# A change to a kernel

A Trainium2 kernel in raw Bass. Each change is traced through the code before it is run; then its result is given, and at the end why.

## The inputs

The reference program's inputs, by name, type and shape:

~~~text
x: float32 [8, 100, 512]
ctx_1024: float32 [8, 722, 512]
mask_BxS2_bk0: bool [8, 722]
g_xattn: float32 [2]
g_ffn: float32 [2]
L0_xattn_ln_x_g: float32 [512]
L0_xattn_ln_x_b: float32 [512]
L0_xattn_ln_l_g: float32 [512]
L0_xattn_ln_l_b: float32 [512]
L0_xattn_Wq: float32 [512, 1024]
L0_xattn_Wkv: float32 [512, 2048]
L0_xattn_Wout: float32 [1024, 512]
L0_xattn_ln_o_g: float32 [512]
L0_xattn_ln_o_b: float32 [512]
L0_ffn_router_w: float32 [512, 4]
L0_ffn_router_b: float32 [4]
L0_ffn_w1: float32 [4, 512, 2048]
L0_ffn_w3: float32 [4, 512, 2048]
L0_ffn_w2: float32 [4, 2048, 512]
L1_xattn_Wq: float32 [512, 512]
L1_xattn_bq: float32 [512]
L1_xattn_Wk: float32 [512, 512]
L1_xattn_bk: float32 [512]
L1_xattn_Wv: float32 [512, 512]
L1_xattn_bv: float32 [512]
L1_xattn_Wo: float32 [512, 512]
L1_xattn_bo: float32 [512]
L1_ffn_Wg: float32 [8, 512]
L1_ffn_W1: float32 [8, 1024, 512]
L1_ffn_W2: float32 [8, 1024, 512]
L1_ffn_W3: float32 [8, 512, 1024]
~~~

## The kernel

This version passes the check below. Parts that the changes do not touch are left out, as marked.

~~~python
import concourse.bass as bass
from concourse import mybir
from contextlib import ExitStack, contextmanager
F32 = mybir.dt.float32
F32R = mybir.dt.float32r
U8 = mybir.dt.uint8
ALU = mybir.AluOpType
ACT = mybir.ActivationFunctionType
AX = mybir.AxisListType
class Chain:
    def __init__(self, eng, sem):
        self.eng, self.sem, self.base, self.n = eng, sem, 1, 0
# ... lines 13 to 24 left out
class RoutingAhead:
    def __init__(self, nc, name, ctx, x_shape, router_t, bias, logits):
        B, M, D = x_shape
        P = 128
        KD, E = D // P, router_t.shape[1]
        self.router_t, self.bias, self.experts = router_t, bias, E
        self.loads = 1 if bias is None else 2
        self.loaded, self.stored = (nc.alloc_semaphore(f"{name}_ahead_{n}") for n in ("loaded", "stored"))
        self.logits = logits[:, 0:B * E].rearrange("p (b e) -> p b e", e=E)
        self.r_t = ctx.enter_context(nc.sbuf_tensor(f"{name}_ahead_r_t", [P, KD, E], F32))
        if bias is not None:
            self.r_bias = ctx.enter_context(nc.sbuf_tensor(f"{name}_ahead_r_bias", [P, E], F32))
        self.xn_dram = nc.dram_tensor(f"{name}_xn", [B * M, D], F32, kind="Internal").ap()
    def load(self, eng):
        E = self.experts
        eng.dma_start(self.r_t[:, :, :], self.router_t.rearrange("(k p) e -> p k e", p=128), allow_slow_non_contiguous=True).then_inc(self.loaded, 16)
        if self.bias is not None:
            eng.dma_start(self.r_bias[:, :], self.bias.rearrange("(a e) -> a e", a=1).to_broadcast([128, E])).then_inc(self.loaded, 16)
def perceiver_attention(nc, ctx_rows, x_in, keep_mask, ln_x_g, ln_x_b, ln_l_g, ln_l_b, wq, wkv, wout,
                        ln_o_g, ln_o_b, gate, x_out, ahead):
    B, M, D = x_in.shape
    N = ctx_rows.shape[1]
    P = 128
    HD = 64
# ... lines 49 to 51 left out
    KD = D // P
    KEYS = N + M
    CT = (N + P - 1) // P
# ... lines 55 to 57 left out
    KT = (KEYS + P - 1) // P
    END = KT - 1
# ... lines 60 to 64 left out
    BANK = 512
# ... lines 66 to 72 left out
    QP = PAIRS // 2
    HM = HB * M
    with ExitStack() as ctx:
        def sb(name, shape, dt=F32, where=ctx):
            return where.enter_context(nc.sbuf_tensor("a_" + name, shape, dt))
        def ps(name, shape):
            return ctx.enter_context(nc.psum_tensor("a_" + name, shape, F32))
        def sem(name):
            return nc.alloc_semaphore("a_" + name)
# ... lines 82 to 89 left out
        rows = sb("rows", [P, CT, D])
# ... lines 91 to 108 left out
        probs_t = sb("probs_t", [P, 2, KT * M])
# ... lines 110 to 197 left out
        y_ready = sem("y_ready")
# ... lines 199 to 245 left out
        for part in range(2):
# ... lines 247 to 275 left out
        def wait_read(eng, *keys):
            for bank in range(2):
                uses = [kv_use[key] for key in keys if kv_use[key] % 2 == bank]
                if uses:
                    eng.wait_ge(kv_free[bank], max(uses) // 2 + 1)
# ... lines 281 to 286 left out
        def _(sp):
            def load_rows(b):
                full = P * (CT - 1)
                sp.dma_start(rows[:, 0:CT - 1, :], ctx_rows[b, 0:full, :].rearrange("(t p) d -> p t d", p=P)).then_inc(rows_loaded, 16)
                sp.dma_start(rows[0:CROWS[-1], CT - 1, :], ctx_rows[b, full:N, :]).then_inc(rows_loaded, 16)
# ... lines 292 to 300 left out
            def load_weights(n):
                k, half = n % KD, n // KD
                sp.dma_start(stage[k], wkv[P * k:P * k + P, INNER * half:INNER * half + INNER]).then_inc(w_loaded[n], 16)
# ... lines 304 to 306 left out
            def store_normal(b):
                sp.wait_ge(xn_done, b + 1)
                sp.dma_start(ahead.xn_dram[M * b:M * b + M, :], normal_of(b)).then_inc(ahead.stored, 16)
            for h in range(2):
                sp.dma_start(lat[0:M, HB * h:HB * h + HB, :], x_in[HB * h:HB * h + HB].rearrange("b p d -> p b d")).then_inc(l_loaded[h], 16)
# ... lines 312 to 324 left out
            sp.dma_start(res[0:M, :], x_in[0, :, :]).then_inc(res_loaded, 16)
# ... lines 326 to 348 left out
            for b in range(B):
# ... lines 350 to 355 left out
                sp.dma_start(v_sb[0:HD, :, END, :], vt_dram[b // 2 * 2:b // 2 * 2 + 2, first:first + HD, :].rearrange("u p d -> p u d")).then_inc(vt_loaded, 16)
# ... lines 357 to 361 left out
                if b:
                    sp.wait_ge(x_done, b)
                    sp.dma_start(x_out[b - 1, :, :], tail[0:M, :]).then_inc(x_stored, 16)
                    sp.dma_start(res[0:M, :], x_in[b, :, :]).then_inc(res_loaded, 16)
# ... lines 366 to 376 left out
            sp.wait_ge(ahead.stored, 16 * B)
        @block.gpsimd
        def _(pool):
            pool.sem_inc(pool_chain, 1)
# ... lines 381 to 410 left out
        def _(act):
# ... lines 412 to 417 left out
            def prepare(p, t):
# ... lines 419 to 423 left out
                nc.scalar.activation(kvin_hi[p % 2][:, :, c:c + n], src, ACT.Copy).then_inc(in_hi_done, 1)
# ... lines 425 to 431 left out
            def values(i, v):
                half, t = divmod(v, END)
# ... lines 434 to 439 left out
                nc.scalar.activation(v_sb[0:n, half, t, :], kv_bank("v", i, v)[0:n, 0:HALF], ACT.Copy).then_inc(kv_sem("v", i, v), 1)
            def tail_values(u):
                act.wait_ge(v_ready, u + 1)
                nc.scalar.activation(wout_sb[:, u, :], kv_bank("tail", u), ACT.Copy).then_inc(kv_sem("tail", u), 1)
            def keys(n, part):
                c, w = PART[part]
                act.wait_ge(k_ready, 2 * n + part + 1)
                if n:
                    act.wait_ge(s_ready, 2 * n)
                nc.scalar.activation(k_hi[:, c:c + w], kv_bank("k", n, part)[:, 0:w], ACT.Copy).then_inc(k_hi_done, 1)
            def move_t(n, x):
# ... lines 451 to 454 left out
                nc.scalar.activation(probs_t[:, x, M * a:M * b], t_ps[:, 0:M * (b - a)], ACT.Copy).then_inc(ta_done, 1)
            def move_next(b):
# ... lines 457 to 459 left out
                nc.scalar.activation(xn_t[:, :, :], turn_bank(b).rearrange("p (k q) -> p k q", q=P)[:, :, 0:M], ACT.Copy).then_inc(turn_sem(b), 1)
# ... lines 461 to 464 left out
            def weights(n):
# ... lines 466 to 468 left out
                nc.scalar.activation((wk_hi, wv_hi)[n // KD][:, n % KD, :], stage[n % KD], ACT.Copy).then_inc(w_hi_done, 1)
            def high_latents(h):
                for k in range(KD):
                    act.wait_ge(lat_t_done, KD * h + k + 1)
                    nc.scalar.activation(lt_hi[:, k, HM * h:HM * h + HM], lat_t[:, k, HM * h:HM * h + HM], ACT.Copy).then_inc(lt_hi_done, 1)
# ... lines 474 to 531 left out
        def _(pe):
# ... lines 533 to 557 left out
            def values(i, v):
                half, t = divmod(v, END)
# ... lines 560 to 571 left out
            def tail_values(u):
                pair, half = divmod(u, 2)
# ... lines 574 to 579 left out
            def keys(n, part, ks):
# ... lines 581 to 583 left out
                if ks[0] == 0:
                    if hp == 0:
                        wait_read(pe, *(("in", i, t) for t in range(NEED[part])))
                        if part:
                            pe.wait_ge(lt_loaded, 32 * (i + 1) + 32 * ((i + 1) // 2))
                    wait_kv("k", n, part)
# ... lines 590 to 619 left out
            def attend(n):
                i, hp = divmod(n, PAIRS)
                half = hp // QP
                pe.wait_ge(ta_done, 2 * n + 2)
                pe.wait_ge(tb_done, 2 * n + 2)
                if hp % QP == 0:
                    wait_read(pe, *(("v", i, END * half + t) for t in range(END)))
# ... lines 627 to 634 left out
            def finish(i):
# ... lines 636 to 640 left out
                ins.then_inc(y_ready, 1)
# ... lines 642 to 650 left out
            def route_next(b):
                if b == 0:
                    pe.wait_ge(ahead.loaded, 16 * ahead.loads)
# ... lines 654 to 664 left out
            def finish_last(*ks):
# ... lines 666 to 670 left out
                if ks[-1] == PAIRS - 1:
                    ins.then_inc(y_ready, 1)
# ... lines 673 to 743 left out
        def _(dve):
            dve.sem_inc(chain, 1)
# ... lines 746 to 783 left out
            def keys(n, part):
                c, w = PART[part]
                dve.wait_ge(k_hi_done, 2 * n + part + 1)
                nc.vector.tensor_tensor(k_lo[:, c:c + w], kv_bank("k", n, part)[:, 0:w], k_hi[:, c:c + w].bitcast(F32),
                                        ALU.subtract).then_inc(kv_sem("k", n, part), 1)
# ... lines 789 to 798 left out
            def move_t(n, x):
# ... lines 800 to 803 left out
                nc.vector.tensor_copy(probs_t[:, x, M * a:M * b], t_ps[:, 0:M * (b - a)]).then_inc(tb_done, 1)
            def move_o(n):
                i, hp = divmod(n, PAIRS)
                dve.wait_ge(o_ready, n + 1)
                if i:
                    dve.wait_ge(y_ready, i)
                nc.vector.tensor_copy(out_t[:, hp, :], o_ps[:, 0:M]).then_inc(o_free, 1)
            def project(i):
                dve.wait_ge(y_ready, i + 1)
                if i:
                    dve.wait_ge(xt_ready, i)
                    dve.wait_ge(ahead.stored, 16 * i)
# ... lines 816 to 823 left out
            def finish(i):
                y = y_bank(i) if i == B - 1 else tail
                own.link(nc.vector.scalar_tensor_tensor(tail[0:M, :], y[0:M, :], mean_var[0:M, OUT, 0:1], gain_o[0:M, :], ALU.subtract, ALU.mult))
                if i == B - 1:
                    dve.sem_inc(kv_sem("y", i), 1)
# ... lines 829 to 841 left out
            def keep_logits(b):
                dve.wait_ge(routed, b + 1)
                if b == 0:
                    dve.wait_ge(ahead.loaded, 16 * ahead.loads)
                nc.vector.tensor_tensor(ahead.logits[0:M, b, :], route_bank(b)[0:M, 0:ahead.experts], ahead.r_bias[0:M, :], ALU.add).then_inc(route_sem(b), 1)
            def weights(n):
# ... lines 848 to 965 left out
TOP = 2
# ... lines 967 to 971 left out
PARTS = (slice(0, 96), slice(96, 100))
class ExpertTensors:
    def __init__(self, nc, name, ctx, B, tokens, D, E, core, last):
        P = 128
        KD, FG = D // P, HIDDEN // E
        def sb(n, shape, dt=F32, where=ctx):
            return where.enter_context(nc.sbuf_tensor(f"{name}_{n}", shape, dt))
        self.wab_hi = sb("wab_hi", [P, E, KD, 2 * FG], F32R)
        with ExitStack() as early:
            self.wab_raw = sb("wab_raw", [P, E, KD, 2 * FG], where=early)
        self.wab_lo = sb("wab_lo", [P, E, KD, 2 * FG], F32R)
        with ExitStack() as front:
            self.scratch = sb("scratch", [P, 5200], where=front)
            self.at_row = sb("at_row", [P, B * TOP, P], F32R, where=front)
            self.in_slot = sb("in_slot", [P, B * TOP, 2, slots(tokens, E)], F32R, where=front)
        self.y_got = self.x_res = None
        if last:
            with ExitStack() as back:
                self.y_got = sb("y_got", [P, B, TOP, D], where=back)
                self.x_res = sb("x_res", [P, B, D], where=back)
        self.x_hi = sb("x_hi", [P, core, KD, P], F32R)
        self.x_lo = sb("x_lo", [P, core, KD, P], F32R)
def gated_experts(nc, name, x_in, routing, pieces, gate, gates, y_pairs, x_out, core, tensors=None, ahead=None, handed=None):
    B, M, D = x_in.shape
    P = 128
    T = B * M
    PAD = B // 2
    KD = D // P
    E = routing.experts
    FG = HIDDEN // E
    FC = FG // P
    G = pieces.shape[0]
# ... lines 1004 to 1006 left out
    SLOTS = slots(T, E)
    CORE, TAIL = core, SLOTS - core
    RING = 4
    BANK = 512
# ... lines 1011 to 1014 left out
    PAIR = 2
# ... lines 1016 to 1018 left out
    with ExitStack() as ctx:
        def sb(n, shape, dt=F32, where=ctx):
            return where.enter_context(nc.sbuf_tensor(f"{name}_{n}", shape, dt))
        def sem(n):
            return nc.alloc_semaphore(f"{name}_{n}")
        if tensors is None:
            tensors = ExpertTensors(nc, name, ctx, B, T, D, E, core, x_out is not None)
# ... lines 1026 to 1043 left out
        def cut(*dims):
# ... lines 1045 to 1052 left out
            return piece
        chosen = cut(B, E)
        sums = [cut(PAD + B, E) for _ in range(4)]
        pos = cut(B, E)
        above, equal = (cut(B, E, E) for _ in range(2))
        before, starts_of = (cut(E, E) for _ in range(2))
# ... lines 1059 to 1062 left out
        slot_at = cut(SLOTS + 1)
        token = cut(1)
        unused_at = cut(SLOTS)
        token_of = cut(B)
        pair_of = cut(B, TOP)
        reached = cut(B * TOP, SLOTS + 1)
        filled = cut(E, TILES)
        count, start, end = cut(E), cut(E), cut(E)
        passed = cut(SLOTS, E)
        expert_f = cut(SLOTS)
        banks = ctx.enter_context(nc.psum_tensor(f"{name}_banks", [P, 8, BANK], F32))
        H, HT_T, Y = 0, 2, 4
        POS, CONST = 0, 7
        EARLY = 6
# ... lines 1077 to 1083 stand in the diff
        const_done = sem("const_done")
        tanh_done = sem("tanh_done")
        iota_ready = sem("iota_ready")
        shift_done = sem("shift_done")
        exp_done = sem("exp_done")
        chosen_done = sem("chosen_done")
# ... lines 1090 to 1099 left out
        raw_loaded = [both(f"raw_loaded{n}") for n in range(RING)]
# ... lines 1101 to 1103 left out
        h_ready, s_done, h_done, t_ready = both("h_ready"), both("s_done"), both("h_done"), both("t_ready")
        hi_done, lo_done, y_ready, add_done = both("hi_done"), both("lo_done"), both("y_ready"), both("add_done")
        block = ctx.enter_context(nc.Block())
        H0, LO0, ADD0, LOW0 = 2, 2, 4, 1
        SIZE = (CORE, TAIL)
# ... lines 1109 to 1118 left out
        def wait_low(eng, q, g, c):
            eng.wait_ge((wlo_pool, wlo_dve)[by_dve(g, c)][q], LOW0 + low_count[g, c])
# ... lines 1121 to 1133 left out
        def wait_raw(eng, q, n):
            if q == 0 and n < DIRECT:
                eng.wait_ge(direct_loaded[n // 2], 16)
            elif in_place(n):
                g, c = divmod(n, PIECES)
                eng.wait_ge(place_loaded[(c - NEAR) // PAIR][q], 16 * g)
            else:
                turn, slot = divmod(ringed[q].index(n), RING)
                eng.wait_ge(raw_loaded[slot][q], 16 * (turn + 1))
# ... lines 1143 to 1156 left out
        def _(sp):
            for n in range(0, DIRECT, 2):
                sp.dma_start(y_acc[:, n:n + 2, :], pieces[0, n:n + 2, :, :].rearrange("c p d -> p c d")).then_inc(direct_loaded[n // 2], 16)
            def load(q, n):
                g, c = divmod(n, PIECES)
                if in_place(n):
                    if c == NEAR:
                        sp.wait_ge(h_ready[q], SIZE[q] * g)
                    if (c - NEAR) % PAIR == 0:
                        to = tensors.wab_raw[:, :, :, :].rearrange("p e k f -> p (e k f)")[:, BANK * c:BANK * (c + PAIR)].rearrange("p (c d) -> p c d", d=D)
                        sp.dma_start(to, pieces[g, c:c + PAIR, :, :].rearrange("c p d -> p c d")).then_inc(place_loaded[(c - NEAR) // PAIR][q], 16)
                    return
                slot = ringed[q].index(n)
                if slot >= RING:
                    wait_low(sp, q, *divmod(ringed[q][slot - RING], PIECES))
# ... lines 1172 to 1174 left out
                sp.dma_start(raw[:, slot % RING, :], pieces[g, c, :, :]).then_inc(raw_loaded[slot % RING][q], 16)
            sp.dma_start(tanh_g[:, :], gate.to_broadcast([P, 1])).then_inc(c_loaded, 16)
            def load_again():
                if x_out is not None:
                    sp.dma_start(x_res[0:M, :, :], x_in.rearrange("b p d -> p b d")).then_inc(x_again, 16)
            for n in range(DIRECT, G * PIECES):
                load(0, n)
            sp.wait_ge(expert_done, 2)
            used = sp.value_load(expert[0:1, SLOTS:SLOTS + 1], min_val=0, max_val=SLOTS)
            with sp.If(used > CORE):
                for n in range(G * PIECES):
# ... lines 1186 to 1198 stand in the diff
            rows = y_pairs[1:1 + TOP * T, :].rearrange("(b m k) d -> m b (k d)", m=M, k=TOP)
            for b in range(B):
                for p in PARTS:
                    sp.dma_start(of_tokens(y_got[p, b:b + 1, :, :]), rows[p, b:b + 1, :]).then_inc(y_loaded[b], 16)
            stores = 0
            for b in range(B):
# ... lines 1205 to 1210 left out
        def _(pool):
            for q in range(2):
                pool.sem_inc(wlo_pool[q], LOW0)
# ... lines 1214 to 1221 left out
            for n in range(4):
                nc.gpsimd.memset(sums[n][:, 0:PAD, :], 0.0).then_inc(const_done, 1)
# ... lines 1224 to 1235 left out
            def gather_rows(q):
                for s in range(SIZE[q]):
# ... lines 1238 to 1242 left out
                    if q == 0 and s + 1 == min(AHEAD, CORE):
                        pool.sem_inc(gathered, 1)
            def scatter_sums(q):
                for s in range(SIZE[q]):
                    n = FIRST[q] + s
                    pool.wait_ge(add_done[q], ADD0 + SIZE[q] * (G - 1) + s + 1)
                    nc.gpsimd.indirect_dma_start(y_pairs[:, :], bass.IndirectOffsetOnAxis(ap=rows_at[:, 1, n:n + 1], axis=0),
                                                 y_acc[:, s, :], None).then_inc(y_scattered, 16)
            pool.wait_ge(rows_done, 1)
            gather_rows(0)
            pool.wait_ge(expert_done, 2)
            used = pool.value_load(expert[0:1, SLOTS:SLOTS + 1], min_val=0, max_val=SLOTS)
            low_weights(0, 0, G * PIECES)
            scatter_sums(0)
            with pool.If(used > CORE):
                pool.wait_ge(y_scattered, 16 * CORE)
# ... lines 1259 to 1264 stand in the diff
                n = PIECES * g + c
                wait_raw(act, q, n)
                nc.scalar.activation(split_dst(wab_hi, wy_hi, c), raw_of(q, n), ACT.Copy).then_inc(whi_done[q], 1)
            def split_inner(q, g):
                act.wait_ge(h_ready[q], SIZE[q] * g)
                for c in range(LAST):
                    split(q, g, c)
            def move_tokens(q, s):
                act.wait_ge(st_ready[q], s + 1)
                nc.scalar.activation(x_hi[:, s, :, :], token_bank(s).rearrange("p (k q) -> p k q", q=P), ACT.Copy).then_inc(xhi_done[q], 1)
            def high_hidden(q, g, s):
                act.wait_ge(t_ready[q], SIZE[q] * g + s + 1)
                nc.scalar.activation(ht_hi[:, s, :, :], banks[:, HT_T + s % 2, 0:FG].rearrange("p (f t) -> p f t", t=P),
                                     ACT.Copy).then_inc(hi_done[q], 1)
            def group(q, g, turning):
                for s in range(SIZE[q]):
                    n = SIZE[q] * g + s
                    act.wait_ge(h_ready[q], n + 1)
                    if n >= 2:
                        act.wait_ge(t_ready[q], n - 1)
                    nc.scalar.activation(h_sb[:, s % 2, :], banks[:, H + s % 2, 0:FG], ACT.Silu).then_inc(s_done[q], 1)
# ... lines 1286 to 1289 left out
                    for c in last_pieces(q, g, s):
                        if g:
                            act.wait_ge(y_ready[q], SIZE[q] * g)
# ... lines 1293 to 1303 left out
            used = act.value_load(expert[0:1, SLOTS:SLOTS + 1], min_val=0, max_val=SLOTS)
            move_tokens(0, 0)
            move_tokens(0, 1)
            for g in range(G):
                group(0, g, g == 0)
                if g + 1 < G:
                    split_inner(0, g + 1)
            with act.If(used > CORE):
                act.wait_ge(add_done[0], ADD0 + CORE * G)
                for c in range(LAST):
                    split(1, 0, c)
                for s in range(TAIL):
                    move_tokens(1, s)
                for g in range(G):
# ... lines 1318 to 1325 stand in the diff
            nc.tensor.matmul(banks[:, CONST, 0:P], ones, earlier, start=True, stop=True)
            nc.tensor.matmul(banks[:, CONST, P:P + 1], earlier, ones[:, 0:1], start=True, stop=True).then_inc(iota_ready, 1)
            pe.wait_ge(chosen_done, 1)
            flat = "p b e -> p (b e)"
            nc.tensor.matmul(banks[:, POS, B * E:2 * B * E], ones[0:M, :], chosen[0:M, :, :].rearrange(flat), start=True, stop=True).then_inc(count_ready, 1)
            nc.tensor.matmul(banks[0:M, POS, 0:B * E], earlier[0:M, 0:M], chosen[0:M, :, :].rearrange(flat), start=True, stop=True).then_inc(count_ready, 1)
# ... lines 1332 to 1337 left out
            for i in range(B * TOP):
                if i % B == 0:
                    pe.wait_ge(at_row_done, i // B + 1)
                ins = nc.tensor.matmul(banks[:, CONST, 0:2 * SLOTS], at_row[0:M, i, :], in_slot[0:M, i, :, :].rearrange("p t s -> p (t s)"),
                                       start=(i == 0), stop=(i == B * TOP - 1))
            ins.then_inc(rows_ready, 1)
            slot_expert += [expert_of(s) for s in range(EARLY, CORE)]
# ... lines 1345 to 1352 left out
            def hidden(q, g, s, e):
# ... lines 1354 to 1357 left out
                ins.then_inc(h_ready[q], 1)
# ... lines 1359 to 1364 left out
            def project(q, g, s, e):
# ... lines 1366 to 1370 left out
                ins.then_inc(y_ready[q], 1)
            def first_group(q, turning, experts):
                size = SIZE[q]
# ... lines 1374 to 1391 left out
            def other_groups(q, experts):
                size = SIZE[q]
# ... lines 1394 to 1425 left out
            with pe.If(used > CORE):
                pe.wait_ge(add_done[0], ADD0 + CORE * G)
                for s in range(TAIL):
                    turn_tokens(1, s)
                pe.wait_ge(xlo_done[1], TAIL)
# ... lines 1431 to 1434 left out
        def _(dve):
            dve.sem_inc(chain, 1)
            for q in range(2):
                dve.sem_inc(h_done[q], H0)
                dve.sem_inc(lo_done[q], LO0)
                dve.sem_inc(add_done[q], ADD0)
                dve.sem_inc(wlo_dve[q], LOW0)
# ... lines 1442 to 1479 left out
            nc.vector.tensor_scalar(expert[:, 0:SLOTS], expert_f[0:1, :], float(E - 1), None, ALU.min).then_inc(expert_done, 1)
# ... lines 1481 to 1512 left out
            nc.vector.tensor_copy(rows_at[:, 0, :], banks[:, CONST, 0:SLOTS]).then_inc(rows_done, 1)
# ... lines 1514 to 1516 left out
            nc.vector.tensor_copy(expert[:, SLOTS:SLOTS + 1], end[0:1, E - 1:E]).then_inc(expert_done, 1)
# ... lines 1518 to 1525 left out
            def add(q, g, s):
                n = SIZE[q] * g + s
                dve.wait_ge(y_ready[q], n + 1)
                if g == 0:
                    nc.vector.tensor_copy(y_acc[:, s, :], banks[:, Y + s % 4, :]).then_inc(add_done[q], 1)
                else:
                    dve.wait_ge(add_done[q], ADD0 + n - SIZE[q] + 1)
                    nc.vector.tensor_tensor(y_acc[:, s, :], y_acc[:, s, :], banks[:, Y + s % 4, :], ALU.add).then_inc(add_done[q], 1)
            def group(q, g, turning):
                size = SIZE[q]
                for s in range(size):
                    n = size * g + s
                    dve.wait_ge(s_done[q], n + 1)
                    nc.vector.tensor_tensor(h_sb[:, s % 2, :], h_sb[:, s % 2, :], banks[:, H + s % 2, FG:2 * FG], ALU.mult).then_inc(h_done[q], 1)
# ... lines 1540 to 1569 left out
            used = dve.value_load(expert[0:1, SLOTS:SLOTS + 1], min_val=0, max_val=SLOTS)
            for g in range(G):
                group(0, g, g == 0)
            with dve.If(used > CORE):
                dve.wait_ge(add_done[0], ADD0 + CORE * G)
                for c in range(LAST):
                    split(1, 0, c)
                for s in range(TAIL):
                    low_tokens(1, s)
                for g in range(G):
                    group(1, g, False)
            if x_out is None:
# ... lines 1582 to 1587 left out
                                                         ALU.mult, ALU.add)
                    if k == 0:
                        own.link(ins)
                ins.then_inc(x_done, 1)
class ContextAhead:
    def __init__(self, nc, ctx, over, tokens, ctx_pieces, wk_t, wv_t):
# ... lines 1594 to 1642 stand in the diff
def strided_attention(nc, x_in, y_pairs, gates, ahead, sums, wq_t, bias_qkv, wo_t, bo, gate, x_out, routing):
    B, M, D = x_in.shape
    P = 128
    H = 16
    HD = D // H
    KD = D // P
    QH = P // HD
    HH = H // 2
    T = B * M
    HT = T // 2
    HB = B // 2
    BJ = ahead.width // QH
    J = BJ // B
    BANK = 512
    RING = sums.RING
    EPS = 1e-5
    SCALE = HD ** -0.5
    with ExitStack() as ctx:
        def sb(n, shape, dt=F32, where=ctx):
            return where.enter_context(nc.sbuf_tensor("g_" + n, shape, dt))
        def sem(n):
            return nc.alloc_semaphore("g_" + n)
        with ExitStack() as early:
            first_lo = sb("first_lo", [P, RING, TOP, D], F32R, where=early)
        sb("sums", [P, (RING * TOP + B) * D])
        y_got, x_mid, sums_of, x_loaded, y_loaded = sums.y_got, sums.x_mid, sums.of, sums.x_loaded, sums.y_loaded
        with ExitStack() as early:
            wo_raw, _, wq_raw = (sb(n, [P, KD, D], where=early) for n in ("wo_raw", "between", "wq_raw"))
        wo_lo, wo_hi = (sb(n, [P, KD, D], F32R) for n in ("wo_lo", "wo_hi"))
        wq_lo, wq_hi = (sb(n, [P, KD, D], F32R) for n in ("wq_lo", "wq_hi"))
        k_bd = sb("k_bd", [P, KD, B, QH * J])
        v_t = sb("v_t", [P, KD, BJ])
# ... lines 1675 to 1681 left out
        ident = sb("ident", [P, P])
        stats = sb("stats", [P, B, 6])
        mean_var = sb("mean_var", [P, B, 2])
        std = sb("std", [P, B])
        rstd = sb("rstd", [P, B])
        xn_hi, xn_lo = ahead.xn_hi, ahead.xn_lo
# ... lines 1688 to 1696 stand in the diff
        next_t = [room[b // fits][:, KD * M * (b % fits):KD * M * (b % fits + 1)].rearrange("p (k q) -> p k q", q=M) for b in range(B)]
        v_nat = y_got[:, :, :, :].rearrange("p u k d -> p (u k) d")
        banks = ctx.enter_context(nc.psum_tensor("g_banks", [P, 8, BANK], F32))
        S, VN, TP, O, Y = 0, 4, 4, 6, 7
        c_loaded = sem("c_loaded")
        bias_loaded = sem("bias_loaded")
# ... lines 1703 to 1732 left out
        t_done = sem("t_done")
# ... lines 1734 to 1755 left out
        def fill_bank(*key):
            return banks[:, bank_use[key] % 4, :]
        def fill_free(*key):
            return bank_free[bank_use[key] % 4]
        def s_banks(n):
            return banks[0:M, S + 2 * (n % 2):S + 2 * (n % 2) + 2, :]
        block = ctx.enter_context(nc.Block())
# ... lines 1763 to 1768 stand in the diff
            ahead.load_piece(sp, 2)
            ahead.load_piece(sp, 3)
            sp.wait_ge(mid_done, B)
            sp.dma_start(wo_raw[:, :, :], wo_t).then_inc(wo_loaded, 16)
            sp.dma_start(tanh_g[:, :], gate.to_broadcast([P, 1])).then_inc(c_loaded, 16)
            sp.dma_start(bo_b[0:M, :], bo.rearrange("(a n) -> a n", a=1).to_broadcast([M, D])).then_inc(c_loaded, 16)
# ... lines 1775 to 1779 left out
            for b in range(B):
                sp.wait_ge(x_done, b + 1)
                sp.dma_start(x_out[b, :, :], x_mid[0:M, b, :]).then_inc(x_stored, 16)
# ... lines 1783 to 1790 left out
        def _(pool):
# ... lines 1792 to 1798 left out
            for b in range(B):
                pool.wait_ge(norm_done, b + 1)
                nc.gpsimd.tensor_tensor(x_mid[0:M, b, :], x_mid[0:M, b, :], bo_b[0:M, :], ALU.add).then_inc(base_done, 1)
        @block.scalar
        def _(act):
            act.wait_ge(bias_loaded, 16)
            nc.scalar.activation(q_bias[:, :], bias[:, 0, :], ACT.Copy, scale=SCALE).then_inc(q_bias_done, 1)
# ... lines 1806 to 1812 left out
            def move_values(c):
                act.wait_ge(kv_ready, 2 * c + 2)
                nc.scalar.activation(v_t[:, c, :], fill_bank("v", c)[:, 0:BJ], ACT.Identity, bias=bias[:, 2, c:c + 1]).then_inc(fill_free("v", c), 1)
# ... lines 1816 to 1819 left out
            def move_tokens(b):
                act.wait_ge(xt_ready, b + 1)
                nc.scalar.activation(xn_hi[:, :, M * b:M * b + M], fill_bank("x", b).rearrange("p (k q) -> p k q", q=P)[:, :, 0:M],
                                     ACT.Copy).then_inc(xhi_done, 1)
# ... lines 1824 to 1832 left out
            for k in range(KD):
                nc.scalar.activation(wq_hi[:, k, :], wq_raw[:, k, :], ACT.Copy).then_inc(wq_hi_done, 1)
# ... lines 1835 to 1852 left out
            def element(b):
                act.wait_ge(vn_ready, b + 1)
                if b == 0:
                    act.wait_ge(mid_done, B)
                nc.scalar.activation(v_nat[0:J, b, :], banks[0:J, VN + b % 4, :], ACT.Copy).then_inc(vn_done, 1)
            def exponent(n):
                act.wait_ge(sub_done, n + 1)
                nc.scalar.activation(probs[0:M, n % 2, :], probs[0:M, n % 2, :], ACT.Exp).then_inc(exp_done, 1)
            def move_t(n, r):
# ... lines 1862 to 1868 stand in the diff
                nc.scalar.activation(std[0:M, b], mean_var[0:M, b, 1], ACT.Sqrt, bias=eps[0:M, :]).then_inc(next_std, 1)
            def move_next(b):
                act.wait_ge(next_turned, b + 1)
                nc.scalar.activation(next_t[b], banks[:, b % 3, :].rearrange("p (k q) -> p k q", q=P)[:, :, 0:M], ACT.Copy).then_inc(next_moved, 1)
            for b in range(B):
                element(b)
# ... lines 1875 to 1877 left out
            for k in range(KD):
                nc.scalar.activation(wo_hi[:, k, :], wo_raw[:, k, :], ACT.Copy).then_inc(wo_hi_done, 1)
            act.wait_ge(c_loaded, 32)
            nc.scalar.activation(tanh_g[:, :], tanh_g[:, :], ACT.Tanh).then_inc(tanh_done, 1)
            for n in range(B):
# ... lines 1883 to 1887 left out
                nc.scalar.activation(xn_hi[:, :, M * n:M * n + M], banks[:, O, 0:KD * M].rearrange("p (k q) -> p k q", q=M),
                                     ACT.Copy).then_inc(ohi_done, 1)
# ... lines 1890 to 1898 left out
            for b in GROUPS[2]:
                move_next(b)
        @block.tensor
        def _(pe):
            pe.wait_ge(ahead.w_loaded, 32)
            def wait_bank(*key):
# ... lines 1905 to 1918 stand in the diff
                wait_bank("x", b)
                for k in range(KD):
                    ins = nc.tensor.transpose(fill_bank("x", b)[:, P * k:P * k + M], x_norm[b // HB][0:M, b % HB, P * k:P * k + P], ident[0:M, 0:M])
                ins.then_inc(xt_ready, 1)
            def queries(n):
                h, m = divmod(n, KD)
                wait_bank("q", n)
                t = slice(HT * h, HT * h + HT)
                c = slice(P * m, P * m + P)
                for k in range(KD):
                    ins = three(nc, fill_bank("q", n)[:, 0:HT], wq_hi[:, k, c], wq_lo[:, k, c], xn_hi[:, k, t], xn_lo[:, k, t] if h else first_lo[:, k, :],
                                k == 0, k == KD - 1)
                ins.then_inc(q_ready, 1)
            def half(h):
# ... lines 1933 to 1938 left out
            for b in range(HB):
                tokens(b)
# ... lines 1941 to 1948 left out
            def element(b):
                if b >= 4:
                    pe.wait_ge(vn_done, b - 3)
                for c in range(KD):
                    ins = nc.tensor.transpose(banks[0:J, VN + b % 4, P * c:P * c + P], v_t[:, c, J * b:J * b + J], ident[:, :])
                ins.then_inc(vn_ready, 1)
            def scores(n):
                if n >= 2:
                    pe.wait_ge(sub_done, n - 1)
                for c in range(KD):
                    at = QH * J * (c % 2)
                    ins = nc.tensor.matmul(s_banks(n)[:, c // 2, at:at + QH * J], q_t[n // HB][c][:, M * (n % HB):M * (n % HB) + M], k_bd[:, c, n, :], start=True, stop=True)
                ins.then_inc(s_ready, 1)
            def transposes(n, r):
                if 4 * n + r >= 2:
                    pe.wait_ge(t_done, 4 * n + r - 1)
                for x in range(4):
                    h = 4 * r + x
                    ins = nc.tensor.transpose(banks[0:J, TP + r % 2, M * x:M * x + M], probs[0:M, n % 2, J * h:J * h + J], ident[0:M, 0:M])
                ins.then_inc(t_ready, 1)
            def attend(n):
                pe.wait_ge(t_done, 4 * n + 4)
                if n:
# ... lines 1972 to 1978 stand in the diff
                pe.wait_ge(olo_done, n + 1)
                if n:
                    pe.wait_ge(x_done, n)
                else:
                    pe.wait_ge(wo_lo_done, KD)
                t = slice(M * n, M * n + M)
                for k in range(KD):
                    ins = three(nc, banks[0:M, Y, :], xn_hi[:, k, t], xn_lo[:, k, t], wo_hi[:, k, :], wo_lo[:, k, :], k == 0, k == KD - 1)
                ins.then_inc(out_ready, 1)
            def turn_next(b):
# ... lines 1989 to 1992 left out
                for k in range(KD):
                    ins = nc.tensor.transpose(banks[:, b % 3, P * k:P * k + M], x_next[b // HB][0:M, b % HB, P * k:P * k + P], ident[0:M, 0:M])
                ins.then_inc(next_turned, 1)
            def route_next(b):
# ... lines 1997 to 1999 left out
                E = routing.experts
                for k in range(KD):
                    ins = nc.tensor.matmul(banks[0:M, ROUTED, E * b:E * b + E], next_t[b][:, k, :], routing.r_t[:, k, :], start=(k == 0), stop=(k == KD - 1))
# ... lines 2003 to 2035 left out
        def _(dve):
            dve.sem_inc(chain, 1)
            own = Chain(dve, chain)
            def combine(b):
                if b % RING == 0:
                    dve.wait_ge(x_loaded[b // RING], 32)
# ... lines 2042 to 2045 left out
                dve.sem_inc(mid_done, 1)
# ... lines 2047 to 2058 left out
            def low_tokens(b):
                dve.wait_ge(xhi_done, b + 1)
                t = slice(M * b, M * b + M)
                nc.vector.tensor_tensor(xn_lo[:, :, t] if b >= HB else first_lo[:, :, t], fill_bank("x", b).rearrange("p (k q) -> p k q", q=P)[:, :, 0:M],
                                        xn_hi[:, :, t].bitcast(F32), ALU.subtract).then_inc(fill_free("x", b), 1)
# ... lines 2064 to 2082 left out
            def rows(t, n):
                return t[0:M, n % 2, :, :].unsqueeze(3).to_broadcast([M, 2, HH, J])
            def lower(n):
# ... lines 2086 to 2090 left out
                nc.vector.tensor_tensor(probs[0:M, n % 2, :].rearrange("p (r h j) -> p r h j", h=HH, j=J), s, rows(s_max, n), ALU.subtract).then_inc(sub_done, 1)
            def divide(n):
# ... lines 2093 to 2097 left out
                nc.vector.tensor_tensor(p, p, rows(s_sum, n), ALU.mult).then_inc(p_done, 1)
# ... lines 2099 to 2148 left out
            nc.vector.tensor_copy(routing.logits[0:M, :, :], banks[0:M, ROUTED, 0:B * routing.experts].rearrange("p (b e) -> p b e", e=routing.experts))
def flamingo_layers(nc, x, ctx_1024, mask_BxS2_bk0, g_xattn, g_ffn,
# ... lines 2151 to 2154 left out
    B, M, D = x.shape
    P = 128
    x1, x3 = (nc.dram_tensor(f"x_after_{n}", x.shape, F32, kind="Internal").ap() for n in (1, 3))
    y1, y2 = (nc.dram_tensor(f"y_{n}", [1 + TOP * B * M + P * slots(B * M, w.shape[1]), D], F32, kind="Internal").ap()
              for n, w in enumerate((f_router_w, m_wg_t)))
    with ExitStack() as ctx:
        logits = ctx.enter_context(nc.sbuf_tensor("logits", [P, B * m_wg_t.shape[1]], F32))
        route1 = RoutingAhead(nc, "f", ctx, x.shape, f_router_w, f_router_b, logits)
        route2 = RoutingAhead(nc, "m", ctx, x.shape, m_wg_t, None, logits)
        gates = ctx.enter_context(nc.sbuf_tensor("gates", [P, B, TOP], F32))
        with nc.cleanup_on_exit():
            perceiver_attention(nc, ctx_1024, x, mask_BxS2_bk0, a_ln_x_g, a_ln_x_b, a_ln_l_g, a_ln_l_b, a_wq, a_wkv, a_wout,
                                a_ln_o_g, a_ln_o_b, g_xattn[0:1], x1, route1)
        least = -(-B * M * TOP // P)
        even = m_wg_t.shape[1] * -(-B * M * TOP // m_wg_t.shape[1] // P)
        with nc.cleanup_on_exit(), ExitStack() as held:
            with ExitStack() as early:
# ... lines 2172 to 2178 stand in the diff
        with nc.cleanup_on_exit():
            gated_experts(nc, "m", x3, route2, m_pieces, g_ffn[1:2], gates, y2, out, even)
_INS = ["x_rolled", "ctx_1024", "mask_BxS2_bk0", "g_xattn", "g_ffn",
        "L0_xattn_ln_x_g", "L0_xattn_ln_x_b", "L0_xattn_ln_l_g", "L0_xattn_ln_l_b", "L0_xattn_Wq", "L0_xattn_Wkv",
        "L0_xattn_Wout", "L0_xattn_ln_o_g", "L0_xattn_ln_o_b",
        "L0_ffn_router_w", "L0_ffn_router_b",
        "g_wq_t", "g_wk_t", "g_wv_t", "g_wo_t", "g_bias_qkv", "L1_xattn_bo", "g_ctx",
        "m_wg_t", "f_pieces", "m_pieces"]
def weight_pieces(np, w_a, w_b, w_y):
    E, D, F = w_a.shape
    P = 128
    KD, FG = D // P, HIDDEN // E
    G, FC = F // FG, FG // P
    ab = np.stack([np.asarray(w).reshape(E, KD, P, G, FG) for w in (w_a, w_b)], axis=4)
    ab = ab.transpose(3, 2, 0, 1, 4, 5).reshape(G, P, -1, D).transpose(0, 2, 1, 3)
    y = np.asarray(w_y).reshape(E, G, FC, P, D).transpose(1, 0, 2, 3, 4).reshape(G, E * FC, P, D)
    return np.ascontiguousarray(np.concatenate([ab, y], axis=1))
def context_pieces(np, rows, heads, together):
    B, N, D = rows.shape
    P = 128
    J, C = N // heads, heads // together
    a = rows[:, 0:J * heads, :].reshape(B, J, C, together, D // P, P)
    return np.ascontiguousarray(a.transpose(2, 4, 5, 3, 0, 1).reshape(C, D // P, P, together * B * J))
def kernel(**inputs):
# ... lines 2203 to 2218 left out
    for name in _INS:
        a = _np.ascontiguousarray(inputs[name])
        arrays[name] = a
        args.append(nc.dram_tensor(name, a.shape, _mybir.dt.from_np(a.dtype), kind="ExternalInput").ap())
    args.append(nc.dram_tensor("out", inputs["x"].shape, F32, kind="ExternalOutput").ap())
# ... lines 2224 to 2226 left out
~~~

## The check

Each version is built for the chip and then run in the instruction-level simulator with its race detector on. The run must end, and the outputs must be finite and agree with the reference within bounds. A version can fail by a data race, a semaphore race, a deadlock, NaN or inf, wrong values, a read of memory that it has not written, or a refusal by the build. The simulator fills memory that was never written with NaN and refuses most reads of bytes that still belong to an earlier tile.

## Change 1, to the kernel above

~~~diff
--- before.py
+++ after.py
@@ -1077,7 +1077,7 @@
         direct_loaded = [sem(f"direct_loaded{n}") for n in range((DIRECT + 1) // 2)]
         c_loaded = sem("c_loaded")
         rows_loaded = [sem(f"rows_loaded{n}") for n in range(SLOTS)]
-        y_scattered = sem("y_scattered")
+        y_scattered = sem("y_scattered") if handed is None else handed.scattered
         y_loaded = [sem(f"y_loaded{b}") for b in range(B)]
         x_again = sem("x_again")
         x_stored = sem("x_stored")
@@ -1186,13 +1186,35 @@
                     load(1, n)
                 sp.wait_ge(h_ready[1], TAIL * G)
                 load_again()
-                sp.wait_ge(y_scattered, 16 * SLOTS)
+                if ahead is not None:
+                    ahead.load_keys(sp)
+                    ahead.load_values(sp)
+                    ahead.load_piece(sp, 0)
+                    sp.wait_ge(y_ready[1], TAIL * G)
+                    handed.load_stream(sp)
+                else:
+                    sp.wait_ge(y_scattered, 16 * SLOTS)
             with sp.Else():
-                sp.wait_ge(h_ready[0], CORE * G)
-                load_again()
-                sp.wait_ge(y_scattered, 16 * CORE)
+                if ahead is not None:
+                    done = CORE * (G - 1)
+                    sp.wait_ge(h_ready[0], done + 4)
+                    ahead.load_keys(sp)
+                    ahead.load_part(sp, 0, 0)
+                    sp.wait_ge(h_ready[0], done + 6)
+                    ahead.load_part(sp, 0, 1)
+                    sp.wait_ge(h_ready[0], done + 8)
+                    ahead.load_values(sp)
+                    sp.wait_ge(h_ready[0], done + 9)
+                    ahead.load_part(sp, 0, 2)
+                    sp.wait_ge(h_ready[0], done + 12)
+                    ahead.load_part(sp, 0, 3)
+                    sp.wait_ge(y_ready[0], CORE * G)
+                    handed.load_stream(sp)
+                else:
+                    sp.wait_ge(h_ready[0], CORE * G)
+                    load_again()
+                    sp.wait_ge(y_scattered, 16 * CORE)
             if x_out is None:
-                handed.load_half(sp, 0)
                 return
             def of_tokens(t):
                 return t.rearrange("p b k d -> p b (k d)")
@@ -1259,6 +1281,9 @@
                 gather_rows(1)
                 low_weights(1, 0, G * PIECES)
                 scatter_sums(1)
+                pool.wait_ge(y_scattered, 16 * SLOTS)
+            if handed is not None:
+                pool.sem_inc(handed.tail_done, 1)
         @block.scalar
         def _(act):
             def split(q, g, c):
@@ -1318,8 +1343,6 @@
                     group(1, g, False)
                     if g + 1 < G:
                         split_inner(1, g + 1)
-            if ahead is not None:
-                ahead.start(act)
         @block.tensor
         def _(pe):
             pe.wait_ge(const_done, 5)
@@ -1594,49 +1617,75 @@
         self.ctx_pieces, self.wk_t, self.wv_t = ctx_pieces, wk_t, wv_t
         KD, P, self.width = ctx_pieces.shape[1:]
         W = wk_t.shape[2]
+        PIECE = KD * self.width
         def sb(n, shape, dt=F32, where=ctx):
             return where.enter_context(nc.sbuf_tensor("ahead_" + n, shape, dt))
-        w, self.pieces, self.rest, xn = [], [], [], []
-        for c, tensor in enumerate(over):
-            room = KD * self.width + (KD * W if c < 2 else 0)
-            size = 1
-            for d in tensor.shape[1:]:
-                size *= d
-            if c < 2:
-                w.append(sb(("wk", "wv")[c], [P, KD, W]))
-                with ExitStack() as early:
-                    xn.append(sb(("xn_hi", "xn_lo")[c], [P, KD, tokens], F32R, where=early))
-            self.pieces.append(sb(f"piece{c}", [P, KD, self.width]))
-            self.rest.append(sb(f"rest{c}", [P, size - room]))
-        self.wk, self.wv = w
-        self.xn_hi, self.xn_lo = xn
-        self.flat = [t[:, :, :].rearrange("p k n -> p (k n)") for t in self.pieces]
+        def area(tensors):
+            size = 0
+            for tensor in tensors:
+                n = 1
+                for d in tensor.shape[1:]:
+                    n *= d
+                size += n
+            return size
+        weights, rows = area(over[0:2]), area(over[2:4])
+        whole = []
+        with ExitStack() as early:
+            self.xn_hi = sb("xn_hi", [P, KD, tokens], F32R, where=early)
+        whole.append(sb("piece1", [P, PIECE]))
+        with ExitStack() as early:
+            self.xn_lo = sb("xn_lo", [P, KD, tokens], F32R, where=early)
+        whole.append(sb("piece2", [P, PIECE]))
+        last = [sb("piece3_end", [P, PIECE // 2])]
+        self.rest_w = sb("rest_w", [P, weights - 2 * PIECE - PIECE // 2])
+        self.wk, self.wv = (sb(n, [P, KD, W]) for n in ("wk", "wv"))
+        last.insert(0, sb("piece3", [P, PIECE // 2]))
+        sb("between", [P, rows // 2 - 2 * KD * W - PIECE // 2])
+        whole.insert(0, sb("piece0", [P, PIECE]))
+        self.rest_x = sb("rest_x", [P, rows // 2 - PIECE])
+        self.flat, self.last = [t[:, :] for t in whole], [t[:, :] for t in last]
         self.w_loaded = nc.alloc_semaphore("ahead_w_loaded")
+        self.PARTS = (KD, 1, 1, 2)
         self.piece_loaded = [nc.alloc_semaphore(f"ahead_piece_loaded{c}") for c in range(4)]
-    def start(self, eng):
+    def piece(self, c, k):
+        half = self.ctx_pieces.shape[1] // 2
+        t, k = (self.flat[c], k) if c < 3 else (self.last[k // half], k % half)
+        return t[:, self.width * k:self.width * k + self.width]
+    def load_keys(self, eng):
         eng.dma_start(self.wk[:, :, :], self.wk_t).then_inc(self.w_loaded, 16)
+    def load_values(self, eng):
         eng.dma_start(self.wv[:, :, :], self.wv_t).then_inc(self.w_loaded, 16)
-        self.load_piece(eng, 0)
+    def load_part(self, eng, c, part):
+        KD = self.ctx_pieces.shape[1]
+        n = KD // self.PARTS[c]
+        to = self.flat[c][:, n * self.width * part:n * self.width * (part + 1)] if c < 3 else self.last[part]
+        eng.dma_start(to.rearrange("p (k n) -> p k n", n=self.width),
+                      self.ctx_pieces[c, n * part:n * part + n].rearrange("k p n -> p k n")).then_inc(self.piece_loaded[c], 16)
     def load_piece(self, eng, c):
-        eng.dma_start(self.pieces[c][:, :, :], self.ctx_pieces[c].rearrange("k p n -> p k n")).then_inc(self.piece_loaded[c], 16)
+        for part in range(self.PARTS[c]):
+            self.load_part(eng, c, part)
 class SumsAhead:
     RING = 4
-    def __init__(self, nc, ctx, x_in, y_pairs):
+    def __init__(self, nc, ctx, x_in, y_pairs, core):
         B, M, D = x_in.shape
         P = 128
-        self.x_in, self.y_pairs, self.M = x_in, y_pairs, M
+        self.core, self.x_in, self.y_pairs, self.M = core, x_in, y_pairs, M
         self.y_got = ctx.enter_context(nc.sbuf_tensor("sums_y_got", [P, self.RING, TOP, D], F32))
         self.x_mid = ctx.enter_context(nc.sbuf_tensor("sums_x_mid", [P, B, D], F32))
         self.y_more = ctx.enter_context(nc.sbuf_tensor("sums_y_more", [P, B - self.RING, TOP, D], F32))
         self.x_loaded = [nc.alloc_semaphore(f"sums_x_loaded{h}") for h in range(2)]
         self.y_loaded = [nc.alloc_semaphore(f"sums_y_loaded{b}") for b in range(B)]
+        self.scattered, self.tail_done = (nc.alloc_semaphore("sums_" + n) for n in ("scattered", "tail_done"))
     def of(self, b):
         return self.y_got[0:self.M, b, :, :] if b < self.RING else self.y_more[0:self.M, b - self.RING, :, :]
+    def load_stream(self, eng):
+        R = self.RING
+        for h in range(2):
+            for p in PARTS:
+                eng.dma_start(self.x_mid[p, R * h:R * h + R, :], self.x_in[R * h:R * h + R, p, :].rearrange("b p d -> p b d")).then_inc(self.x_loaded[h], 16)
     def load_half(self, eng, h):
-        M, half = self.M, range(self.RING * h, self.RING * h + self.RING)
-        for p in PARTS:
-            eng.dma_start(self.x_mid[p, half.start:half.stop, :], self.x_in[half.start:half.stop, p, :].rearrange("b p d -> p b d")).then_inc(self.x_loaded[h], 16)
-        for b in half:
+        M = self.M
+        for b in range(self.RING * h, self.RING * h + self.RING):
             rows = self.y_pairs[1 + TOP * M * b:1 + TOP * M * (b + 1), :].rearrange("(m k) d -> m (k d)", k=TOP)
             for p in PARTS:
                 eng.dma_start(self.of(b).rearrange("p k d -> p (k d)")[p, :], rows[p, :]).then_inc(self.y_loaded[b], 16)
@@ -1688,9 +1737,9 @@
         x_norm = [y_got[:, :, 0, :], ahead.flat[0][:, KD * T:KD * T + HB * D].rearrange("p (b d) -> p b d", d=D)]
         first_lo = first_lo[:, :, 1, 0:HT]
         q_late = ahead.flat[2][:, 0:KD * HT].rearrange("p (k t) -> p k t", t=HT)
-        q_t = [[*(ahead.rest[2][:, HT * k:HT * k + HT] for k in range(KD - 1)), ahead.rest[3][:, 0:HT]], [q_late[:, k, :] for k in range(KD)]]
+        q_t = [[*(ahead.rest_x[:, HT * k:HT * k + HT] for k in range(KD - 1)), ahead.rest_w[:, 0:HT]], [q_late[:, k, :] for k in range(KD)]]
         probs = ahead.flat[2][:, KD * T:KD * T + 2 * H * J].rearrange("p (u n) -> p u n", u=2)
-        probs_t = ahead.flat[3][:, 0:2 * H * M].rearrange("p (u n) -> p u n", u=2)
+        probs_t = [t[:, 0:H * M] for t in ahead.last]
         x_next = [t[:, KD * T:KD * T + HB * D].rearrange("p (b d) -> p b d", d=D) for t in ahead.flat[0:2]]
         room = [t[:, :, :].rearrange("p k n -> p (k n)") for t in (ahead.wk, ahead.wv)]
         fits = room[0].shape[1] // (KD * M)
@@ -1763,6 +1812,9 @@
         @block.sync
         def _(sp):
             sp.dma_start(bias[:, :, :], bias_qkv).then_inc(bias_loaded, 16)
+            sp.wait_ge(sums.tail_done, 1)
+            sp.wait_ge(sums.scattered, 16 * sums.core)
+            sums.load_half(sp, 0)
             sp.dma_start(wq_raw[:, :, :], wq_t).then_inc(wq_loaded, 16)
             ahead.load_piece(sp, 1)
             sums.load_half(sp, 1)
@@ -1862,7 +1914,7 @@
                 act.wait_ge(t_ready, 4 * n + r + 1)
                 if n >= 2:
                     act.wait_ge(o_ready, n - 1)
-                nc.scalar.activation(probs_t[0:J, n % 2, 4 * M * r:4 * M * r + 4 * M], banks[0:J, TP + r % 2, 0:4 * M], ACT.Copy).then_inc(t_done, 1)
+                nc.scalar.activation(probs_t[n % 2][0:J, 4 * M * r:4 * M * r + 4 * M], banks[0:J, TP + r % 2, 0:4 * M], ACT.Copy).then_inc(t_done, 1)
             def next_deviations(g):
                 act.wait_ge(next_var, g + 1)
                 b = slice(GROUPS[g][0], GROUPS[g][-1] + 1)
@@ -1905,14 +1957,14 @@
                 if bank_use[key] >= 4:
                     pe.wait_ge(fill_free(*key), bank_use[key] // 4)
             def context(c):
-                pe.wait_ge(ahead.piece_loaded[c], 16)
+                pe.wait_ge(ahead.piece_loaded[c], 16 * ahead.PARTS[c])
                 for kind, w in (("k", ahead.wk), ("v", ahead.wv)):
                     wait_bank(kind, c)
                     for k in range(KD):
                         for r in range(QH):
                             h = QH * c + r
                             ins = nc.tensor.matmul(fill_bank(kind, c)[HD * r:HD * r + HD, 0:BJ], w[:, k, HD * h:HD * h + HD],
-                                                   ahead.pieces[c][:, k, BJ * r:BJ * r + BJ], start=(k == 0), stop=(k == KD - 1))
+                                                   ahead.piece(c, k)[:, BJ * r:BJ * r + BJ], start=(k == 0), stop=(k == KD - 1))
                     ins.then_inc(kv_ready, 1)
             def tokens(b):
                 pe.wait_ge(norm_done, b + 1)
@@ -1972,7 +2024,7 @@
                     pe.wait_ge(olo_done, n)
                 for h in range(H):
                     p, c = HD * (h % QH), M * (h // QH)
-                    ins = nc.tensor.matmul(banks[p:p + HD, O, c:c + M], v_nat[0:J, n, HD * h:HD * h + HD], probs_t[0:J, n % 2, M * h:M * h + M],
+                    ins = nc.tensor.matmul(banks[p:p + HD, O, c:c + M], v_nat[0:J, n, HD * h:HD * h + HD], probs_t[n % 2][0:J, M * h:M * h + M],
                                            start=True, stop=True)
                 ins.then_inc(o_ready, 1)
             def project(n):
@@ -2172,7 +2224,7 @@
                 tensors = ExpertTensors(nc, "f", early, B, B * M, D, f_router_b.shape[0], least + least % 2, False)
             ahead = ContextAhead(nc, held, (tensors.wab_hi, tensors.wab_lo, tensors.x_hi, tensors.x_lo), B * M, g_ctx, g_wk_t, g_wv_t)
             with ExitStack() as early:
-                sums = SumsAhead(nc, early, x1, y1)
+                sums = SumsAhead(nc, early, x1, y1, least + least % 2)
             with nc.cleanup_on_exit():
                 gated_experts(nc, "f", x1, route1, f_pieces, g_ffn[0:1], gates, y1, None, least + least % 2, tensors, ahead, sums)
             strided_attention(nc, x1, y1, gates, ahead, sums, g_wq_t, g_bias, g_wo_t, g_bo, g_xattn[1:2], x3, route2)
~~~

### Trace

1. Hunks in order.
- `y_scattered` becomes `handed.scattered` when `handed` is given.
- The SP tails of both branches gain `ahead.load_keys`, `load_values` and `handed.load_stream`, with `load_piece` in the If and `load_part` in the Else. The scatter wait stays only when `ahead is None`, and the closing `load_half(sp, 0)` goes.
- Pool waits `16 * SLOTS` in its If, then increments `tail_done`.
- `ahead.start(act)` is removed.
- `ContextAhead` is laid out anew: `xn_hi`, `xn_lo`, `piece0..3`, `rest_w`, `rest_x`, `wk`, `wv`, with `piece_loaded` counted in parts.
- `SumsAhead` gets `core`, `scattered`, `tail_done` and `load_stream`.
- `strided_attention`: `q_t` and `probs_t` move, SP gains two waits and `load_half(sp, 0)`, `context` waits `16 * PARTS[c]`, and `attend` and `move_t` re-index `probs_t`.
- The caller passes `least + least % 2`.

2. Sizes. `PARTS` ends at 100, so M = 100. The code fixes eight batches (`RING = 4`, two halves), so T = 800 and HT = 400. With D = 512, KD = 4. Then `least` = ceil(1600/128) = 13 and CORE = 14. `x_hi` and `x_lo` each hold 14·512 = 7168 words a partition. `flat[0]` must hold 3200 + 2048 = 5248 words, and `rest_x` must hold 1200, so PIECE = 128·J lies between 5248 and 5968. J = 45 gives PIECE = 5760, used below as the example.

3. Does the semaphore handover hold? Pool's `indirect_dma_start(...).then_inc(y_scattered, 16)` runs 14 times for q = 0, giving 224. If the tail runs, Pool waits `16 * SLOTS` before `pool.sem_inc(handed.tail_done, 1)`. The consumer does `wait_ge(sums.tail_done, 1)`, then `wait_ge(sums.scattered, 16 * sums.core)` = 224. Without a tail, 224 is the full total; with one, the total is already complete. `sums` is created outside the inner `cleanup_on_exit`, so the semaphore outlives `gated_experts`. The count closes.

4. Are the early loads on top of live `x_hi`/`x_lo`? Both tensors step 512 words per slot. `wk` is `x_hi` words 0–2047, slots 0–3, loaded after `done + 4`. `wv` is 2048–4095, slots 4–7, after `done + 8`. `piece0` starts at `x_lo` word 0 in parts of 1440: part 0 ends at 1440 (slots 0–2, after 4), part 1 at 2880 (slots 0–5, after 6), part 2 at 4320 (slots 0–8, after 9), part 3 at 5760 (slots 0–11, after 12). The thresholds match the last group's reads, since each `hidden` ends with `then_inc(h_ready[q])`. In the tail branch all loads follow `h_ready[1]` at `TAIL * G`. These close.

5. Part counts. `PARTS = (4, 1, 1, 2)`, and `load_part` adds 16 each, so piece 0 reaches 64 and piece 3 reaches 32. `context` waits `16 * ahead.PARTS[c]`: 64, 16, 16, 32. `w_loaded` still gets 32 from SP in place of Activation. `piece(3, k)` picks `last[k // 2]` and column `k % 2`, as loaded. These close.

6. `load_stream` writes `x_mid` after `y_ready[0]` reaches `CORE * G`, while the last adds and scatters still read `y_acc`. Whether `x_mid` lies over `y_acc` depends on allocations in lines 1026 to 1043, which are left out. No claim is made. Likewise, the buffers that `strided_attention` writes first are not all printed.

7. `probs_t`. Each half is `t[:, 0:H * M]`, 1600 words, and each `last` tensor holds PIECE/2 = 2880. `move_t` writes up to column 1600 and `attend` reads the same slices. It fits.

8. New overlays. The passing layout put `xn_hi` at the start of `piece0` and `xn_lo` at the start of `piece1`. The new code allocates `xn_hi` in an `early` stack, closes it and allocates `piece1` there, then opens `xn_lo`, closes it and allocates `piece2` there. After `whole.insert(0, sb("piece0", ...))`, `flat` is `[piece0, piece1, piece2]`. So `xn_lo` now occupies `flat[2]` words 0–3199.

Who else uses those words? The unchanged line `q_late = ahead.flat[2][:, 0:KD * HT]` takes words 0–1599. `probs` starts at `KD * T` = 3200, clear of it.

9. Do the lifetimes of `xn_lo` and `q_late` meet? `xn_lo` column (k, token) is word 800k + token. `queries(n)` for h = 1 reads `xn_lo[:, k, 400:800]`: words 400–799 for k = 0 and 1200–1599 for k = 1, again for each m = 0..3. The result for m goes to `q_t[1][m]`, words 400m to 400m + 399.
- m = 0 writes 0–399, which the h = 1 reads do not touch.
- m = 1 writes 400–799, exactly `xn_lo` for k = 0, which queries m = 2 and m = 3 still read.
- m = 3 writes 1200–1599 after its own matmul, the last reader.

10. Does any wait hold the m = 1 move behind the m = 2 and m = 3 matmuls? Each query ends with `then_inc(q_ready, 1)`. PE's guard for a later query is `wait_bank("q", n)`, which waits only for the earlier use of that bank among four. It orders nothing about `q_late` words, because those were in a separate piece before. The move itself is in left-out lines; unless it waits for all four queries, the move's write and the later matmuls' reads of words 400–799 are unordered.

11. A second meeting does not depend on that. `project(n)` reads `xn_lo[:, k, t]` with `t = M*n`, after `olo_done`, so the low part of output n is written there. For n = 0 that covers words 0–99 and 800–899, which are `q_late` m = 0 and m = 2 for token block 4. `scores(4)` reads `q_t[1][c][:, 0:100]` afterwards. Those queries would be overwritten, giving wrong values even on an ordered schedule.

12. `xn_hi` over `piece1` is also suspect. `low_tokens` uses `first_lo` for b < HB, which fits the old `piece1` place being busy with context during the first half. `xn_hi` is now written there from b = 0 by `move_tokens`, which waits only for `xt_ready`. The PE order of `context(1)` against `tokens(0)` is left out, so this is a possible second race with the piece-1 load and its matmuls.

13. Weighing. The semaphores, part counts and early-load thresholds hold. The layout change moves `xn_lo` under `q_late` and `xn_hi` under `piece1` without moving their users. Unordered write and read of words 400–799 comes before the overwritten queries could show in outputs, and the race detector is on. The forecast is a data race, with wrong values as the alternative.

Verdict before the run: it fails with a data race (chance of passing: 8 in 100).

### Result

The version failed with a data race.

~~~text
RaceCondition: Single-core race (core 0)
WRITE(ahead_xn_hi) without proper synchronization with prior op WRITE(ahead_piece1) that updates ahead_piece_loaded1 to 16, but this WRITE only waited on ahead_piece_loaded1 >= 0 since its last clear or decrement (48 increments before that are not counted). The prior op is SDMA packets on HWDGE queue of SP (qSPDynamicHW) engines 0,1,2,3,4,5,6,7,8,9,10,11,12,13,14,15 (#288 on engine 0).
Prior Instruction I-19742 :  SP DMACopy out=[dt.float32@ahead_piece1_set:[[5760, 128], [1440, 4], [1, 1440]]] in=[dt.float32@g_ctx_set+737280:[[1440, 128], [184320, 4], [1, 1440]]] queue=qSPDynamicHW mode=Copy oob_is_err=True cce_op=AluOpType.bypass single_packet=False ant_dge_precooked=True  update:S[ahead_piece_loaded1]+=16
Current Instruction I-19840 : ACT Activation wait:S[g_xt_ready]>=1 out=[dt.float32r@ahead_xn_hi_set:[[3200, 128], [800, 4], [1, 100]]] in=[dt.float32@g_banks_set+1024:[[4096, 128], [128, 4], [1, 100]], 0, 1, 0] func=ActivationFunctionType.Copy  update:S[g_xhi_done]++1
~~~

## Trying a fix

Steps 12 and 8 found it: `WRITE(ahead_xn_hi)` lands on `ahead_piece1`, with `ahead_piece_loaded1` uncounted. The repair restores both old pairs: `xn_hi` over `piece0`, `xn_lo` over `piece1`. Extra waits would leave step 11's overwrite of `q_late` by `xn_lo`; moving both allocations cures both.

~~~diff
--- before.py
+++ after.py
@@ -1632,8 +1632,6 @@
         whole = []
         with ExitStack() as early:
-            self.xn_hi = sb("xn_hi", [P, KD, tokens], F32R, where=early)
+            self.xn_lo = sb("xn_lo", [P, KD, tokens], F32R, where=early)
         whole.append(sb("piece1", [P, PIECE]))
-        with ExitStack() as early:
-            self.xn_lo = sb("xn_lo", [P, KD, tokens], F32R, where=early)
         whole.append(sb("piece2", [P, PIECE]))
         last = [sb("piece3_end", [P, PIECE // 2])]
@@ -1642,4 +1640,6 @@
         last.insert(0, sb("piece3", [P, PIECE // 2]))
         sb("between", [P, rows // 2 - 2 * KD * W - PIECE // 2])
+        with ExitStack() as early:
+            self.xn_hi = sb("xn_hi", [P, KD, tokens], F32R, where=early)
         whole.insert(0, sb("piece0", [P, PIECE]))
         self.rest_x = sb("rest_x", [P, rows // 2 - PIECE])
~~~

Every piece keeps its address, so the early-load thresholds stand. `xn_hi` and `xn_lo` take 3200 words of 5760, clear of `x_norm` and `x_next` from word 3200, and `q_late`'s words of `piece2` are clear of `xn_lo` again. The consumers' order is that of the passing kernel, with `context` now waiting for 64 on piece 0. The remaining risk is a hidden fault in the handover or in buffers placed by left-out lines; the printed counts and space totals agree, so passing is likely. Chance of passing: 87 in 100.

The patched version passed the check.

The pass confirms that the old pairing removes the reported race and shows no other; the patched version was not run on a chip. The patch cures the fault and adds no wait. Both `xn` tensors moved in one patch, so the `xn_lo` move is not proven alone. The early loads, split parts and later scatter wait all stay. The two diffs move none of the calls that set the consumers' order, but that order itself stands partly in left-out lines.

## Why change 1 failed

The rule comes from the message: an engine's write that follows an SP DMA's load into the same bytes must be ordered after that DMA's completion, by its own wait or by one carried through another engine. Before the change `xn_hi` lay over `piece0`, and likely `context(0)` ran first on PE and carried that wait.

A chip could be harmed too (not run): a load landing first loses piece words before `context(1)` reads them, and one landing later spoils `xn_hi` if it is still to be read. The Trainium skill's DMA page says that only the full 16 means the data has landed.

The trace in hindsight. The lead cause, `xn_lo` under `q_late` in steps 8 to 11, is not the pair in the message. Step 12 named the real pair, but as "a possible second race"; the message's `>= 0` shows that no wait on the piece-1 load reached the write. The example PIECE of 5760 in step 2 matches the message, and the word ranges in steps 9 and 11 recount correctly. Step 10 rested on left-out move lines and step 11 on the order of `project(0)` and `scores(4)`; no run shows either. The patched version lacks that overlay, since `xn_lo` returns under `piece1` and `q_late` stays in `piece2`. It keeps the early loads of steps 4 and 6, which the simulator passed; the chip stays open.

To carry over. When a change moves which buffers share bytes, list every writer and reader of each new overlay pair, and find what orders each write against the other accesses. Where an SP DMA's load comes first and an engine's write follows, a wait for its full count, made by the engine that writes over it or carried to that engine, gives that order.
